# A change to a kernel

A Trainium2 kernel in raw Bass. Each change is traced through the code before it is run; then its result is given, and at the end why.

## The inputs

From the reference program:

~~~python
kernel_name = 'mk_xattn_ffn_d1_seqx_r4_36ae3f'
~~~

The reference program's inputs, by name, type and shape:

~~~text
x: float32 [4, 512, 512]
ctx_512: float32 [4, 512, 128]
L0_xattn_W0: float32 [8, 128, 64]
L0_xattn_a_self0: float32 [8, 64]
L0_xattn_a_neigh0: float32 [8, 64]
L0_xattn_b0: float32 [8, 64]
L0_xattn_W1: float32 [8, 512, 64]
L0_xattn_a_self1: float32 [8, 64]
L0_xattn_a_neigh1: float32 [8, 64]
L0_xattn_b1: float32 [8, 64]
L0_ffn_w_gating: float32 [2, 512, 2048]
L0_ffn_w_linear: float32 [2048, 512]
~~~

## The kernel

This version passes the check below. Parts that the changes do not touch are left out, as marked.

~~~python
from contextlib import ExitStack
import concourse.bass as bass
from concourse import mybir
P = 128
F32 = mybir.dt.float32
BF16 = mybir.dt.bfloat16
FP8 = mybir.dt.float8e4
U32 = mybir.dt.uint32
I32 = mybir.dt.int32
RADD = bass.bass_isa.ReduceOp.add
RMAX = bass.bass_isa.ReduceOp.max
ALU = mybir.AluOpType
ACT = mybir.ActivationFunctionType
AX = mybir.AxisListType
LRELU_ALPHA = 0.2
MASK_VAL = -1e10
LN_EPS = 1e-5
# ... lines 18 to 23 left out
    def add(self, k=1):
        self.n += k
        return self.base + self.n
def dense_program(nc, T):
    x, ctx_in, out = T["x"], T["ctx"], T["out"]
    B, N, D = x.shape
    FI = ctx_in.shape[2]
    H, _, O = T["W0"].shape
    HID = T["wg"].shape[2]
    NT = N // P
    KD = D // P
    HB = HID // P
    assert H * O == D and FI == P and N == 512 and D == 512
    with ExitStack() as st:
        def sb(name, shape, dt=F32):
            return st.enter_context(nc.sbuf_tensor("d_" + name, shape, dt))
        def ps(name, shape, dt=F32):
            return st.enter_context(nc.psum_tensor("d_" + name, shape, dt))
        def sem(name):
            return st.enter_context(nc.semaphore("d_" + name))
        ident = sb("ident", [P, P])
        ident_b = sb("ident_b", [P, P], BF16)
        ones8 = sb("ones8", [H, P])
        W = [sb("W0", [P, 1, D]), sb("W1", [P, KD, D])]
# ... lines 48 to 50 left out
        w_gating = sb("w_gating", [P, 2 * KD, HID], BF16)
        w_linear = sb("w_linear", [P, HB, D], BF16)
        x_t = sb("x_t", [P, NT, D])
        ctx_t = sb("ctx_t", [P, NT, FI])
# ... lines 55 to 76 left out
        gate16 = sb("gate16", [P, N], BF16)
        gelu16 = sb("gelu16", [P, N], BF16)
        up16 = sb("up16", [P, N], BF16)
        act16 = sb("act16", [P, N], BF16)
        acts = sb("acts", [P, HB, N], BF16)
# ... lines 82 to 120 left out
        gate16_ready = sem("gate16_ready")
        gelu_ready = sem("gelu_ready")
        acts_ready = sem("acts_ready")
        fvec = sem("fvec")
        down_ready = sem("down_ready")
        out_ready = sem("out_ready")
        STAGES = 2 * KD + HB // KD
        stage = work[:, :, :].rearrange("p a b -> p (a b)")
# ... lines 129 to 265 left out
        def _(dve):
# ... lines 267 to 277 left out
                    def step(ins):
                        ins.then_inc(vec, 1)
                        dve.wait_ge(vec, count.add())
# ... lines 281 to 285 left out
            with dve.Fori(0, B) as b:
                count = Count(b * VEC_N + 3 * STAGES)
                def step(ins):
                    ins.then_inc(vec, 1)
                    dve.wait_ge(vec, count.add())
                def spacer():
                    V.memset(stat[:, 7:8], 0.0)
                def moments(src, n):
                    for t in range(NT):
                        last = V.bn_stats(bn6[:, t, :], src[:, t, :])
                    step(last)
                    spacer()
                    for t in range(NT):
                        last = V.bn_aggr(mv[:, t, :], bn6[:, t, :])
                    step(last)
                    V.tensor_scalar(std[:, :], mv[:, :, 1], LN_EPS, None, ALU.add).then_inc(var_ready, 1)
                    dve.wait_ge(std_ready, b * 2 + n)
                    step(V.reciprocal(rstd[:, :], std[:, :]))
# ... lines 304 to 311 left out
                for l in range(2):
# ... lines 313 to 323 left out
                    V.tensor_copy(attn_nT[:, :], ps_bc[0:H, :]).then_inc(vec, 1)
                    attn_nT_written = count.add()
                    with dve.Fori(0, H) as h:
                        j = b * (2 * H) + h + l * H
                        hcount = Count(j * HVEC_N)
                        def hstep(ins):
                            ins.then_inc(hvec, 1)
                            dve.wait_ge(hvec, hcount.add())
                        dve.wait_ge(vec, attn_nT_written)
                        V.tensor_scalar(attn_nT1[:, :], attn_nT[:, :], ident[0:H, bass.ds(h, 1)], None,
                                        ALU.mult).then_inc(row_picked, 1)
                        dve.wait_ge(row_spread, j + 1)
                        for t in range(NT):
# ... lines 337 to 342 left out
                            V.tensor_scalar(stat[:, 0:1], stat[:, 2:3], -1.0, None, ALU.mult).then_inc(max_ready, 1)
# ... lines 344 to 350 left out
                    for t in range(NT):
                        last = V.tensor_tensor(gat[:, t, :], gat[:, t, :], bias[:, l, :], ALU.add)
# ... lines 353 to 355 left out
                    last = V.scalar_tensor_tensor(out=gat[:, :, :], in0=work[:, :, :], scalar=-1.0, in1=gat[:, :, :],
                                                  op0=ALU.add, op1=ALU.max)
                    if l == 0:
                        last.then_inc(hidden_ready, 1)
# ... lines 360 to 365 left out
                for t in range(NT):
                    last = V.tensor_scalar(xq8[:, t, :], x_t[:, t, :], mv[:, t, 0:1], rstd[:, t:t + 1],
# ... lines 368 to 371 left out
                with dve.Fori(0, HB) as hb:
                    f = b * HB + hb
                    fcount = Count(f * FVEC_N)
                    def fstep(ins):
                        ins.then_inc(fvec, 1)
                        dve.wait_ge(fvec, fcount.add())
                    dve.wait_ge(gate_ready, b * HB + hb + 1)
                    V.tensor_copy(gate16[:, :], ps_big[:, 0, :]).then_inc(gate16_ready, 1)
                    fstep(V.tensor_copy(up16[:, :], ps_big[:, 1, :]))
                    dve.wait_ge(gelu_ready, f + 1)
                    fstep(V.tensor_tensor(act16[:, :], gelu16[:, :], up16[:, :], ALU.mult))
                    quantise(acts[:, bass.ds(hb, 1), :], act16[:, :], e1[:, :], e2[:, :], fstep).then_inc(acts_ready, 1)
                    fstep(V.tensor_copy(stat[:, 5:6], mv[:, 0, 0:1]))
                    assert fcount.n == FVEC_N
                dve.wait_ge(down_ready, b + 1)
                dve.wait_ge(stored, b * 16)
                for t in range(NT):
                    step(V.tensor_copy(y16[:, :], ps_big[:, t, :]))
                    ins = V.tensor_tensor(out_t[:, t, :], x_t[:, t, :], y16[:, :], ALU.add)
                    if t < NT - 1:
                        step(ins)
                ins.then_inc(out_ready, 1)
                assert count.n == VEC_N
def fast_program(nc, T, bad_flag):
    x, ctx_in, out = T["x"], T["ctx"], T["out"]
    B, N, D = x.shape
    FI = ctx_in.shape[2]
    H, _, O = T["W0"].shape
    HID = T["wg"].shape[2]
    NT, KD, HB = N // P, D // P, HID // P
# ... lines 402 to 407 stand in the diff
        def sem(name):
            return st.enter_context(nc.semaphore("f_" + name))
        ident = sb("ident", [P, P])
        ident_b = sb("ident_b", [P, P], BF16)
        ones = sb("ones", [P, 1])
        x_t = sb("x_t", [P, B * NT, D])
        top8 = sb("top8", [P, B * NT, 8])
# ... lines 415 to 421 stand in the diff
        bias0 = sb("bias0", [P, KD])
        bias1 = sb("bias1", [P, D])
        h_T = sb("h_T", [P, 2, KD, N])
# ... lines 425 to 430 stand in the diff
        std0 = sb("std0", [P, B * NT])
        bn1 = sb("bn1", [P, B * NT, 6])
        mv1 = sb("mv1", [P, B * NT, 2])
        var1 = sb("var1", [P, B * NT])
        std1 = sb("std1", [P, B * NT])
        rstd1 = sb("rstd1", [P, B * NT])
        xq8 = sb("xq8", [P, NT, D], FP8)
# ... lines 438 to 458 stand in the diff
        row = sb("row", [P, 4, B * NT])
# ... lines 460 to 470 stand in the diff
        bias_loaded = sem("bias_loaded")
        late_loaded = sem("late_loaded")
        stage_loaded = [sem(f"stage_loaded{i}") for i in range(RING)]
        consts_zero = sem("consts_zero")
        ident_ready = sem("ident_ready")
        vec = sem("vec")
        src1_ready = sem("src1_ready")
# ... lines 478 to 485 stand in the diff
        std0_ready = sem("std0_ready")
        var_ready = sem("var_ready")
# ... lines 488 to 542 stand in the diff
                    ins = sp.dma_start(stage[:, i % RING, :].rearrange("p (k n) -> p k n", k=KD), wl_dram[i - 2 * KD])
                ins.then_inc(stage_loaded[i % RING], 16)
            for l in range(2):
                for s, name in enumerate(("as", "an")):
                    sp.dma_start(a_vec[:, s, l, :],
# ... lines 548 to 554 stand in the diff
        def _(pool):
            G = nc.gpsimd
            G.memset(ones[:, :], 1.0).then_inc(consts_zero, 1)
            G.memset(ident[:, :], 0.0).then_inc(consts_zero, 1)
            pool.wait_ge(consts_zero, 2)
            G.affine_select(out=ident[:, :], in_=ident[:, :], compare_op=ALU.not_equal, fill=1.0,
# ... lines 561 to 592 stand in the diff
                    pool.wait_ge(prod_used, s)
# ... lines 594 to 635 stand in the diff
                            mm = pe.matmul(dst[:, :], h_T[:, b % 2, k, t * P:(t + 1) * P], W1[:, k, :],
                                           start=(k == 0), stop=(k == KD - 1))
                        mm.then_inc(ready, 1)
                elif kind == "X":
                    pe.wait_ge(xqb_ready, b + 1)
                    for k in range(KD):
                        dst, ready = take((step, k))
                        for t in range(NT):
                            mm = pe.transpose(dst[:, :].bitcast(BF16)[:, t * P:(t + 1) * P],
# ... lines 645 to 713 stand in the diff
                    act.wait_ge(var0_ready, 1)
                    S.activation(std0[:, :], var0[:, :], ACT.Sqrt).then_inc(std0_ready, 1)
                act.wait_ge(var_ready, b + 1)
                S.activation(std1[:, b * NT:(b + 1) * NT], var1[:, b * NT:(b + 1) * NT], ACT.Sqrt).then_inc(std_ready, 1)
            def widen(b):
# ... lines 719 to 725 stand in the diff
                    for k in range(KD):
                        exp_part((step, k), bias0[:, k:k + 1])
# ... lines 728 to 751 stand in the diff
            count = Count(0)
            done = {}
            def did(name, ins):
                ins.then_inc(vec, 1)
                done[name] = count.add()
            def after(*names):
                dve.wait_ge(vec, max(done[n] for n in names))
# ... lines 759 to 781 stand in the diff
                        tile = (f"D{b}", s)
                        n = ELU[tile]
                        dve.wait_ge(exp_ready, n + 1)
# ... lines 785 to 802 stand in the diff
                        did(("min", n), V.tensor_scalar(e[:, n % DE, :], e[:, n % DE, :], 1.0, -1.0, ALU.min, ALU.add))
                    if 2 <= s < NT + 2:
# ... lines 805 to 821 stand in the diff
                    ins = V.bn_aggr(mv1[:, t, :], bn1[:, t, :])
                step(ins)
                V.tensor_scalar(var1[:, b * NT:(b + 1) * NT], mv1[:, b * NT:(b + 1) * NT, 1], LN_EPS, None,
                                ALU.add).then_inc(var_ready, 1)
            def normalise(b):
                dve.wait_ge(std_ready, b + 1)
                step(V.reciprocal(rstd1[:, b * NT:(b + 1) * NT], std1[:, b * NT:(b + 1) * NT]))
                if b:
                    dve.wait_ge(xqb_ready, b)
                for t in range(NT):
                    i = b * NT + t
                    ins = V.tensor_scalar(xq8[:, t, :], x_t[:, i, :], mv1[:, i, 0:1], rstd1[:, i:i + 1],
# ... lines 834 to 864 stand in the diff
                dve.wait_ge(bounds_reduced, 3)
                dve.wait_ge(std0_ready, 1)
                s = [small[:, 8 * i:8 * i + 1] for i in range(8)]
                step(V.tensor_reduce(small[:, 2:4], bound_all[:, :, 0, :], AX.X, ALU.max))
                step(V.tensor_tensor(s[1], small[:, 2:3], small[:, 3:4], ALU.add))
                step(V.tensor_reduce(row[:, 0:1, :].rearrange("p a (s h) -> p (a s) h", s=2),
# ... lines 871 to 877 stand in the diff
                step(V.scalar_tensor_tensor(out=s[6], in0=s[2], scalar=s[4], in1=s[5], op0=ALU.mult, op1=ALU.add))
                step(V.tensor_scalar(s[7], s[6], 2.0 * 1.01, 200.0 + ROUNDING, ALU.mult, ALU.add))
                step(V.reciprocal(row[:, 0, :], std0[:, :]))
                step(V.tensor_tensor(row[:, 1, :], top8[:, :, 0], top8[:, :, 1], ALU.subtract))
                step(V.tensor_tensor(row[:, 1, :], row[:, 1, :], row[:, 0, :], ALU.mult))
                step(V.tensor_tensor(row[:, 2, :], top8[:, :, 0], mv0[:, :, 0], ALU.subtract))
                step(V.tensor_tensor(row[:, 2, :], row[:, 2, :], row[:, 0, :], ALU.mult))
                step(V.tensor_scalar(row[:, 2, :], row[:, 2, :], ROUNDING, s[7], ALU.mult, ALU.add))
                step(V.tensor_scalar(row[:, 1, :], row[:, 1, :], -0.999 * MASK_VAL, None, ALU.mult))
# ... lines 887 to 903 stand in the diff
        bad_flag = st.enter_context(nc.sbuf_tensor("bad_flag", [P, 2], I32))
        fast_program(nc, T, bad_flag)
        redo = nc.values_load(bad_flag[0:1, 0:1], min_val=0, max_val=1)
# ... lines 907 to 915 left out
def kernel(**inputs):
# ... lines 917 to 922 left out
    for short, name in _INS.items():
        a = _np.ascontiguousarray(inputs[name])
        arrays[f"in_{name}_dram"] = a
        T[short] = nc.dram_tensor(f"in_{name}_dram", a.shape, _mybir.dt.from_np(a.dtype), kind="ExternalInput").ap()
    T["out"] = nc.dram_tensor("out_dram", inputs["x"].shape, _mybir.dt.float32, kind="ExternalOutput").ap()
# ... lines 928 to 930 left out
~~~

## The check

Each version is built for the chip and then run in the instruction-level simulator with its race detector on. The run must end, and the outputs must be finite and agree with the reference within bounds. A version can fail by a data race, a semaphore race, a deadlock, NaN or inf, wrong values, a read of memory that it has not written, or a refusal by the build. The simulator fills memory that was never written with NaN and refuses most reads of bytes that still belong to an earlier tile.

## Change 1, to the kernel above

~~~diff
--- before.py
+++ after.py
@@ -402,6 +402,7 @@
     NP = 2 * KD + HB // KD
     RING = 3
     DE = 4
+    BANKS = 4
     with ExitStack() as st:
         def sb(name, shape, dt=F32):
             return st.enter_context(nc.sbuf_tensor("f_" + name, shape, dt))
@@ -415,7 +416,7 @@
         at8 = sb("at8", [P, B * NT, 8], U32)
         src1 = sb("src1", [P, B * NT], U32)
         src2 = sb("src2", [P, B * NT], U32)
-        ctx_g = sb("ctx_g", [P, B * NT, FI])
+        ctx_t = sb("ctx_t", [P, B * NT, FI])
         ctx_T = sb("ctx_T", [P, 2, N])
         W0 = sb("W0", [P, D])
         W1 = sb("W1", [P, KD, D])
@@ -425,6 +426,7 @@
         y = sb("y", [P, DE, N])
         e = sb("e", [P, DE, N])
         g = sb("g", [P, DE, N])
+        g_src = sb("g_src", [P, NT, N])
         bn0 = sb("bn0", [P, B * NT, 6])
         mv0 = sb("mv0", [P, B * NT, 2])
         var0 = sb("var0", [P, B * NT])
@@ -438,21 +440,24 @@
         xqb = sb("xqb", [P, NT, D], BF16)
         x_T = sb("x_T", [P, 2, KD, N], BF16)
         stage = sb("stage", [P, RING, HID])
-        square = sb("square", [P, HID], BF16)
         w_gating = sb("w_gating", [P, 2 * KD, HID], FP8)
         w_linear = sb("w_linear", [P, HB, D], FP8)
-        gelu = sb("gelu", [P, 2, N], BF16)
+        gate16 = sb("gate16", [P, 2, N], BF16)
+        gelu16 = sb("gelu16", [P, 2, N], BF16)
+        up16 = sb("up16", [P, 3, N], BF16)
+        act16 = sb("act16", [P, 2, N], BF16)
         acts = sb("acts", [P, 2, HB, N], FP8)
         a_vec = sb("a_vec", [P, 2, 2, D])
-        prod = sb("prod", [P, 1 + KD, D])
         score_w = sb("score_w", [P, 2, 1 + KD, H])
-        w0_abs = sb("w0_abs", [P, D])
-        ctx_all = prod[:, :, :].rearrange("p a b -> p (a b)")[:, 0:NT * B * FI]
+        spare = stage[:, :, :].rearrange("p a b -> p (a b)")
+        prod = spare[:, 0:(1 + KD) * D].rearrange("p (c d) -> p c d", d=D)
+        w0_abs = spare[:, (1 + KD) * D:(2 + KD) * D]
+        w0_sum = spare[:, (2 + KD) * D:(3 + KD) * D]
+        square = spare[:, (3 + KD) * D:(3 + KD) * D + HID // 2].bitcast(BF16)
         w_sumsq = sb("w_sumsq", [P, NP])
         out_sum = sb("out_sum", [P, B * NT])
         bound = sb("bound", [P, 2 * (1 + KD) * H])
         bound_all = sb("bound_all", [P, 2, 1 + KD, H])
-        w0_sum = sb("w0_sum", [P, D])
         peak = sb("peak", [P, 2])
         peak_all = sb("peak_all", [P, 2])
         small = sb("small", [P, 64])
@@ -460,11 +465,11 @@
         ok = sb("ok", [P, 2 * B * NT + NP])
         ok_min = sb("ok_min", [P, 1])
         bad = sb("bad", [P, 1])
-        gat_ps = [st.enter_context(nc.psum_tensor(f"f_gat{i}", [P, 512], F32)) for i in range(2)]
+        bank_ps = [st.enter_context(nc.psum_tensor(f"f_bank{i}", [P, 512], F32)) for i in range(BANKS)]
         gate_ps = [st.enter_context(nc.psum_tensor(f"f_gate{i}", [P, 512], F32)) for i in range(2)]
         up_ps = [st.enter_context(nc.psum_tensor(f"f_up{i}", [P, 512], F32)) for i in range(2)]
-        down_ps = [st.enter_context(nc.psum_tensor(f"f_down{i}", [P, 512], F32)) for i in range(2)]
         src_table = nc.dram_tensor("f_src_table", [B * N, 1], U32).ap()
+        g_table = nc.dram_tensor("f_g_table", [B * N, D], F32).ap()
         x_loaded = [sem(f"x_loaded{b}") for b in range(B)]
         W0_loaded = sem("W0_loaded")
         W1_loaded = sem("W1_loaded")
@@ -478,8 +483,11 @@
         table_written = [sem(f"table_written{b}") for b in range(B)]
         src2_loaded = [sem(f"src2_loaded{b}") for b in range(B)]
         ctx_loaded = [sem(f"ctx_loaded{b}") for b in range(B)]
-        gat_ready = [sem(f"gat_ready{i}") for i in range(2)]
-        gat_free = [sem(f"gat_free{i}") for i in range(2)]
+        g_written = [sem(f"g_written{i}") for i in range(DE)]
+        g_gathered = [sem(f"g_gathered{b}") for b in range(B)]
+        g_used = sem("g_used")
+        filled = [sem(f"filled{i}") for i in range(BANKS)]
+        drained = [sem(f"drained{i}") for i in range(BANKS)]
         exp_ready = sem("exp_ready")
         elu_done = sem("elu_done")
         var0_ready = sem("var0_ready")
@@ -488,55 +496,73 @@
         std_ready = sem("std_ready")
         xq_ready = sem("xq_ready")
         xqb_ready = sem("xqb_ready")
-        w_cast = sem("w_cast")
+        w_cast = {engine: sem(f"w_cast_{engine}") for engine in ("act", "dve", "pool")}
         w_squared = sem("w_squared")
         gate_up_ready = sem("gate_up_ready")
+        gate16_ready = sem("gate16_ready")
         gelu_ready = sem("gelu_ready")
+        up16_ready = sem("up16_ready")
+        act16_ready = sem("act16_ready")
         act_ready = sem("act_ready")
-        down_ready = sem("down_ready")
-        out_ready = sem("out_ready")
         stored = sem("stored")
         prod_ready = sem("prod_ready")
         prod_used = sem("prod_used")
-        ctx_all_loaded = sem("ctx_all_loaded")
         bound_ready = sem("bound_ready")
         bounds_reduced = sem("bounds_reduced")
         bad_ready = sem("bad_ready")
         bad_summed = sem("bad_summed")
         flag_ready = sem("flag_ready")
-        PLAN = ["C0", "C1", "D0", "D1", "E0", "C2", "D2", "E1", "X0", "C3", "D3", "U0", "E2", "X1",
-                "N0", "U1", "E3", "X2", "N1", "U2", "X3", "N2", "U3", "N3"]
-        tiles = [(s, i) for s in PLAN if s[0] in "CDEX" for i in range({"C": 1, "D": KD, "E": NT, "X": KD}[s[0]])]
-        GAT = {tile: (n % 2, n // 2 + 1) for n, tile in enumerate(tiles)}
+        PLAN = ["C0", "D0", "C1", "D1", "E0", "C2", "D2", "E1", "C3", "D3", "E2", "X0", "U0", "E3", "X1",
+                "U1", "N0", "X2", "U2", "N1", "X3", "U3", "N2", "N3"]
+        tiles = [(s, i) for s in PLAN if s[0] != "U" for i in range({"C": 1, "D": KD, "E": NT, "X": KD, "N": NT}[s[0]])]
+        BANK = {tile: (n % BANKS, n // BANKS + 1) for n, tile in enumerate(tiles)}
         ELU_TILES = [t for t in tiles if t[0][0] in "DE"]
         ELU = {tile: n for n, tile in enumerate(ELU_TILES)}
         E_COUNT = {tile: n + 1 for n, tile in enumerate(t for t in tiles if t[0][0] == "E")}
-        ACT_PLAN = ["C0", "C1", "D0", "W", "D1", "W", "E0", "S0", "C2", "D2", "W", "Q0", "E1", "S1", "X0", "C3", "D3",
-                    "W", "Q1", "U0", "E2", "S2", "X1", "Q2", "U1", "E3", "S3", "X2", "Q3", "U2", "X3", "U3"]
-        DVE_PLAN = ["D0", "D1", "E0", "D2", "L0", "E1", "D3", "L1", "U0", "E2", "N0", "L2", "U1", "F0", "E3", "N1", "L3",
-                    "U2", "N2", "G0", "U3", "N3"]
+        ACT_PLAN = ["C0", "D0", "C1", "D1", "E0", "K0", "K1", "C2", "D2", "E1", "K3", "K4", "C3", "D3", "S0", "E2",
+                    "K6", "K7", "Q0", "S1", "X0", "Q1", "U0", "S2", "E3", "X1", "Q2", "U1", "S3", "W0", "W1", "W2", "W3",
+                    "X2", "Q3", "U2", "W4", "W5", "W6", "W7", "X3", "U3", "W8", "W9", "W10", "W11"]
+        DVE_PLAN = [("D0",), ("D1",), ("E0", "A0", "A1", "A2", "A3", "B0"), ("D2",),
+                    ("E1", "A4", "A5", "A6", "A7", "K2", "B1"), ("D3",), ("R0",), ("L0",),
+                    ("E2", "A8", "A9", "A10", "A11", "K5", "B2"), ("R1",), ("L1",), ("U0",), ("R2",), ("L2",),
+                    ("E3", "A12", "A13", "A14", "A15", "B3"), ("U1",), ("N0", "R3"), ("L3",), ("U2",),
+                    ("N1", "F0", "F1", "F2"), ("U3",), ("N2", "G0"), ("N3",)]
+        CASTER = {i: "pool" if i >= 2 * KD else "dve" if i in (2, 5) else "act" for i in range(NP)}
+        E_ORDER = [s for s in PLAN if s[0] == "E"]
+        def wait_cast(engine, i):
+            engine.wait_ge(w_cast[CASTER[i]], sum(CASTER[j] == CASTER[i] for j in range(i + 1)))
+        def cast_into(i):
+            return w_gating[:, i, :] if i < 2 * KD else \
+                w_linear[:, (i - 2 * KD) * KD:(i - 2 * KD + 1) * KD, :].rearrange("p a b -> p (a b)")
         block = st.enter_context(nc.Block())
         @block.sync
         def _(sp):
-            sp.dma_start(x_t[:, 0:NT, :], x[0].rearrange("(t p) d -> p t d", p=P)).then_inc(x_loaded[0], 16)
-            sp.dma_start(x_t[:, NT:2 * NT, :], x[1].rearrange("(t p) d -> p t d", p=P)).then_inc(x_loaded[1], 16)
+            def load_ctx(b):
+                sp.dma_start(ctx_t[:, b * NT:(b + 1) * NT, :],
+                             ctx_in[b].rearrange("(t p) f -> p t f", p=P)).then_inc(ctx_loaded[b], 16)
+            def load_x(b):
+                sp.dma_start(x_t[:, b * NT:(b + 1) * NT, :],
+                             x[b].rearrange("(t p) d -> p t d", p=P)).then_inc(x_loaded[b], 16)
+            load_ctx(0)
             sp.dma_start(W0[:, :].rearrange("p (h o) -> p h o", h=H),
                          T["W0"].rearrange("h f o -> f h o")).then_inc(W0_loaded, 16)
-            for b in range(2, B):
-                sp.dma_start(x_t[:, b * NT:(b + 1) * NT, :],
-                             x[b].rearrange("(t p) d -> p t d", p=P)).then_inc(x_loaded[b], 16)
             sp.dma_start(bias0[:, :], T["b0"].rearrange("h o -> (h o)").rearrange("(k p) -> p k", p=P),
                          allow_slow_non_contiguous=True).then_inc(bias_loaded, 16)
             sp.dma_start(bias1[:, :], T["b1"].rearrange("h o -> (h o)").partition_broadcast(P)).then_inc(bias_loaded, 16)
+            load_ctx(1)
             for k in range(KD):
                 sp.dma_start(W1[:, k, :].rearrange("p (h o) -> p h o", h=H),
                              T["W1"][:, k * P:(k + 1) * P, :].rearrange("h f o -> f h o")).then_inc(W1_loaded, 16)
+            load_x(0)
+            for b in range(2, B):
+                load_ctx(b)
             wg_dram = T["wg"].rearrange("g (k p) n -> (g k) p n", p=P)
             wl_dram = T["wl"].rearrange("(c k p) n -> c p k n", p=P, k=KD)
             for i in range(NP):
                 if i >= RING:
-                    sp.wait_ge(w_cast, i - RING + 1)
-                    sp.wait_ge(w_squared, i - RING + 1)
+                    wait_cast(sp, i - RING)
+                if i in (1, 3, 7):
+                    load_x({1: 1, 3: 2, 7: 3}[i])
                 if i < 2 * KD:
                     ins = sp.dma_start(stage[:, i % RING, :], wg_dram[i])
                 else:
@@ -548,7 +574,8 @@
                                  T[f"{name}{l}"].rearrange("h o -> (h o)").partition_broadcast(P)).then_inc(late_loaded, 16)
             for b in range(B):
                 for t in range(NT):
-                    sp.wait_ge(out_ready, b * NT + t + 1)
+                    bank, n = BANK[(f"N{b}", t)]
+                    sp.wait_ge(drained[bank], n)
                     sp.dma_start(out[b, t * P:(t + 1) * P, :], x_t[:, b * NT + t, :]).then_inc(stored, 16)
             sp.wait_ge(stored, 16 * B * NT)
         @block.gpsimd
@@ -561,32 +588,39 @@
                             base=0, pattern=[[-1, P]], channel_multiplier=1).then_inc(ident_ready, 1)
             pool.wait_ge(ident_ready, 1)
             G.tensor_copy(ident_b[:, :], ident[:, :]).then_inc(ident_ready, 1)
-            ctx_rows = ctx_in.rearrange("b n f -> (b n) f")
+            def write(b):
+                for t in range(NT):
+                    n = E_COUNT[(f"E{b}", t)]
+                    pool.wait_ge(elu_done, n)
+                    i = ELU[(f"E{b}", t)] % DE
+                    pool.dma_start(g_table[b * N + t * P:b * N + (t + 1) * P, :], g[:, i, :]).then_inc(g_written[i], 16)
             def compose(b):
+                pool.wait_ge(src1_ready, b + 1)
+                pool.dma_start(src_table[b * N:(b + 1) * N, :].rearrange("(t p) o -> p (t o)", p=P),
+                               src1[:, b * NT:(b + 1) * NT], allow_slow_non_contiguous=True).then_inc(table_written[b], 16)
                 pool.wait_ge(table_written[b], 16)
                 for t in range(b * NT, (b + 1) * NT):
                     G.indirect_dma_start(src2[:, t:t + 1], None, src_table,
                                          bass.IndirectOffsetOnAxis(ap=src1[:, t:t + 1], axis=0)).then_inc(src2_loaded[b], 16)
             def gather(b):
                 pool.wait_ge(src2_loaded[b], 16 * NT)
-                for t in range(b * NT, (b + 1) * NT):
-                    G.indirect_dma_start(ctx_g[:, t, :], None, ctx_rows,
-                                         bass.IndirectOffsetOnAxis(ap=src2[:, t:t + 1], axis=0)).then_inc(ctx_loaded[b], 16)
+                for t in range(NT):
+                    pool.wait_ge(g_written[ELU[(f"E{b}", t)] % DE], 16 * (b + 1))
+                if b:
+                    pool.wait_ge(g_used, b * NT)
+                for t in range(NT):
+                    G.indirect_dma_start(g_src[:, t, :], None, g_table,
+                                         bass.IndirectOffsetOnAxis(ap=src2[:, b * NT + t:b * NT + t + 1], axis=0)).then_inc(g_gathered[b], 16)
             def cast(i):
                 pool.wait_ge(stage_loaded[i % RING], 16 * (i // RING + 1))
-                dst = w_gating[:, i, :] if i < 2 * KD else \
-                    w_linear[:, (i - 2 * KD) * KD:(i - 2 * KD + 1) * KD, :].rearrange("p a b -> p (a b)")
-                G.tensor_copy(dst, stage[:, i % RING, :], saturate=False).then_inc(w_cast, 1)
-            compose(0)
-            compose(1)
-            gather(0)
-            gather(1)
-            compose(2)
-            compose(3)
-            gather(2)
-            gather(3)
-            for i in range(NP):
-                cast(i)
+                G.tensor_copy(cast_into(i), stage[:, i % RING, :], saturate=False).then_inc(w_cast["pool"], 1)
+            for b in range(B):
+                if b == B - 1:
+                    for i in range(2 * KD, NP):
+                        cast(i)
+                write(b)
+                compose(b)
+                gather(b)
             pool.wait_ge(late_loaded, 16 * 4)
             for s in range(2):
                 if s:
@@ -594,42 +628,40 @@
                 for c in range(1 + KD):
                     w = W0[:, :] if c == 0 else W1[:, c - 1, :]
                     G.tensor_tensor(prod[:, c, :], w, a_vec[:, s, min(c, 1), :], ALU.mult).then_inc(prod_ready, 1)
-            pool.wait_ge(prod_used, 2)
-            pool.dma_start(ctx_all.rearrange("p (t f) -> p t f", f=FI),
-                           ctx_rows.rearrange("(t p) f -> p t f", p=P)).then_inc(ctx_all_loaded, 16)
             pool.wait_ge(bound_ready, 3)
             G.partition_all_reduce(bound_all[:, :, :, :].rearrange("p s c h -> p (s c h)"), bound[:, :], P, RADD).then_inc(bounds_reduced, 1)
-            G.partition_all_reduce(w0_sum[:, :], w0_abs[:, :], P, RADD).then_inc(bounds_reduced, 1)
+            G.partition_all_reduce(w0_sum, w0_abs, P, RADD).then_inc(bounds_reduced, 1)
             G.partition_all_reduce(peak_all[:, :], peak[:, :], P, RMAX).then_inc(bounds_reduced, 1)
         @block.tensor
         def _(pe):
             def take(tile):
-                bank, n = GAT[tile]
+                bank, n = BANK[tile]
                 if n > 1:
-                    pe.wait_ge(gat_free[bank], n - 1)
-                return gat_ps[bank], gat_ready[bank]
+                    pe.wait_ge(drained[bank], n - 1)
+                return bank_ps[bank], filled[bank]
+            def wait_drained(*of):
+                for tile in of:
+                    bank, n = BANK[tile]
+                    pe.wait_ge(drained[bank], n)
             pe.wait_ge(ident_ready, 2)
             for step in PLAN:
                 kind, b = step[0], int(step[1])
                 if kind == "C":
-                    pe.wait_ge(ctx_loaded[b], 16 * NT)
+                    pe.wait_ge(ctx_loaded[b], 16)
                     dst, ready = take((step, 0))
                     for t in range(NT):
-                        mm = pe.transpose(dst[:, t * P:(t + 1) * P], ctx_g[:, b * NT + t, :], ident[:, :])
+                        mm = pe.transpose(dst[:, t * P:(t + 1) * P], ctx_t[:, b * NT + t, :], ident[:, :])
                     mm.then_inc(ready, 1)
                 elif kind == "D":
                     pe.wait_ge(W0_loaded, 16)
-                    bank, n = GAT[(f"C{b}", 0)]
-                    pe.wait_ge(gat_free[bank], n)
+                    wait_drained((f"C{b}", 0))
                     for k in range(KD):
                         dst, ready = take((step, k))
                         pe.matmul(dst[:, :], W0[:, k * P:(k + 1) * P], ctx_T[:, b % 2, :],
                                   start=True, stop=True).then_inc(ready, 1)
                 elif kind == "E":
                     pe.wait_ge(W1_loaded, 16 * KD)
-                    for k in range(KD - 2, KD):
-                        bank, n = GAT[(f"D{b}", k)]
-                        pe.wait_ge(gat_free[bank], n)
+                    wait_drained(*((f"D{b}", k) for k in range(KD)))
                     for t in range(NT):
                         dst, ready = take((step, t))
                         for k in range(KD):
@@ -645,69 +677,65 @@
                                               xqb[:, t, k * P:(k + 1) * P], ident_b[:, :])
                         mm.then_inc(ready, 1)
                 elif kind == "U":
-                    for k in range(KD - 2, KD):
-                        bank, n = GAT[(f"X{b}", k)]
-                        pe.wait_ge(gat_free[bank], n)
-                    pe.wait_ge(w_cast, 2 * KD)
+                    wait_drained(*((f"X{b}", k) for k in range(KD)))
+                    for i in range(2 * KD):
+                        if b == 0:
+                            wait_cast(pe, i)
                     for hb in range(HB):
                         i = b * HB + hb
                         if i >= 2:
-                            pe.wait_ge(act_ready, i - 1)
+                            pe.wait_ge(gate16_ready, i - 1)
+                            pe.wait_ge(up16_ready, i - 1)
                         for dst, first in ((gate_ps[i % 2], 0), (up_ps[i % 2], KD)):
                             for k in range(KD):
                                 mm = pe.matmul(dst[:, :], w_gating[:, first + k, hb * P:(hb + 1) * P],
                                                x_T[:, b % 2, k, :], start=(k == 0), stop=(k == KD - 1))
                         mm.then_inc(gate_up_ready, 1)
                 else:
-                    pe.wait_ge(w_cast, NP)
+                    wait_cast(pe, NP - 1)
                     pe.wait_ge(act_ready, HB * (b + 1))
                     for t in range(NT):
-                        i = b * NT + t
-                        if i >= 2:
-                            pe.wait_ge(out_ready, i - 1)
+                        dst, ready = take((step, t))
                         for k in range(HB):
-                            mm = pe.matmul(down_ps[i % 2][:, :], acts[:, b % 2, k, t * P:(t + 1) * P], w_linear[:, k, :],
+                            mm = pe.matmul(dst[:, :], acts[:, b % 2, k, t * P:(t + 1) * P], w_linear[:, k, :],
                                            start=(k == 0), stop=(k == HB - 1))
-                        mm.then_inc(down_ready, 1)
+                        mm.then_inc(ready, 1)
             pe.wait_ge(bad_ready, 1)
-            pe.matmul(gat_ps[0][0:1, 0:1], bad[:, 0:1], ones[:, 0:1], start=True, stop=True).then_inc(bad_summed, 1)
+            pe.matmul(gate_ps[0][0:1, 0:1], bad[:, 0:1], ones[:, 0:1], start=True, stop=True).then_inc(bad_summed, 1)
         @block.scalar
         def _(act):
             S = nc.scalar
             def full(tile):
-                bank, n = GAT[tile]
-                act.wait_ge(gat_ready[bank], n)
-                return gat_ps[bank], gat_free[bank]
-            squares = iter(range(NP))
-            def square_next():
-                i = next(squares, None)
-                if i is not None:
-                    if i:
-                        act.wait_ge(w_squared, i)
-                    act.wait_ge(stage_loaded[i % RING], 16 * (i // RING + 1))
-                    S.activation(square[:, :], stage[:, i % RING, :], ACT.Square,
-                                 accum_out=w_sumsq[:, i:i + 1]).then_inc(w_squared, 1)
+                bank, n = BANK[tile]
+                act.wait_ge(filled[bank], n)
+                return bank_ps[bank], drained[bank]
+            def cast(i):
+                act.wait_ge(stage_loaded[i % RING], 16 * (i // RING + 1))
+                S.activation(cast_into(i), stage[:, i % RING, :], ACT.Copy, saturate=False).then_inc(w_cast["act"], 1)
+            def square_piece(i):
+                if i:
+                    act.wait_ge(w_squared, i)
+                else:
+                    for j in range(NP):
+                        wait_cast(act, j)
+                S.activation(square, cast_into(i), ACT.Square, accum_out=w_sumsq[:, i:i + 1]).then_inc(w_squared, 1)
             def c_part(b):
                 src, free = full((f"C{b}", 0))
                 S.copy(ctx_T[:, b % 2, :], src[:, :]).then_inc(free, 1)
-            for b in range(B):
-                act.wait_ge(src1_ready, b + 1)
-                act.dma_start(src_table[b * N:(b + 1) * N, :].rearrange("(t p) o -> p (t o)", p=P),
-                              src1[:, b * NT:(b + 1) * NT], allow_slow_non_contiguous=True).then_inc(table_written[b], 16)
             act.wait_ge(bias_loaded, 32)
             def exp_part(tile, bias_ap=None):
                 n = ELU[tile]
                 if n >= DE:
                     last = ELU_TILES[n - DE]
                     if last[0][0] == "D":
-                        act.wait_ge(gat_free[GAT[last][0]], GAT[last][1])
+                        act.wait_ge(drained[BANK[last][0]], BANK[last][1])
                     else:
                         act.wait_ge(elu_done, E_COUNT[last])
                 if bias_ap is not None:
                     src, _ = full(tile)
                     S.activation(e[:, n % DE, :], src[:, :], ACT.Exp, bias=bias_ap).then_inc(exp_ready, 1)
                 else:
-                    act.wait_ge(gat_free[GAT[tile][0]], GAT[tile][1])
+                    act.wait_ge(drained[BANK[tile][0]], BANK[tile][1])
                     S.activation(e[:, n % DE, :], y[:, n % DE, :], ACT.Exp).then_inc(exp_ready, 1)
             def sqrt_part(b):
                 if b == B - 1:
@@ -719,7 +747,7 @@
                 act.wait_ge(xq_ready, b + 1)
                 S.copy(xqb[:, :, :], xq8[:, :, :]).then_inc(xqb_ready, 1)
             for step in ACT_PLAN:
-                kind, b = step[0], int(step[1:] or 0)
+                kind, b = step[0], int(step[1:])
                 if kind == "C":
                     c_part(b)
                 elif kind == "D":
@@ -728,24 +756,32 @@
                 elif kind == "E":
                     for t in range(NT):
                         exp_part((step, t))
-                        square_next()
                 elif kind == "S":
                     sqrt_part(b)
                 elif kind == "Q":
                     widen(b)
+                elif kind == "K":
+                    cast(b)
                 elif kind == "W":
-                    square_next()
+                    square_piece(b)
                 elif kind == "X":
                     for k in range(KD):
                         src, free = full((step, k))
                         S.copy(x_T[:, b % 2, k, :], src[:, :].bitcast(BF16)[:, 0:N]).then_inc(free, 1)
                 else:
-                    for hb in range(HB):
-                        i = b * HB + hb
-                        act.wait_ge(gate_up_ready, i + 1)
-                        if i >= 2:
-                            act.wait_ge(act_ready, i - 1)
-                        S.activation(gelu[:, i % 2, :], gate_ps[i % 2][:, :], ACT.Gelu_apprx_tanh).then_inc(gelu_ready, 1)
+                    for hb in range(HB + 1):
+                        if hb < HB:
+                            i = b * HB + hb
+                            act.wait_ge(gate_up_ready, i + 1)
+                            if i >= 2:
+                                act.wait_ge(gelu_ready, i - 1)
+                            S.copy(gate16[:, i % 2, :], gate_ps[i % 2][:, :]).then_inc(gate16_ready, 1)
+                        if hb >= 1:
+                            i = b * HB + hb - 1
+                            act.wait_ge(gate16_ready, i + 1)
+                            if i >= 2:
+                                act.wait_ge(act16_ready, i - 1)
+                            S.activation(gelu16[:, i % 2, :], gate16[:, i % 2, :], ACT.Gelu_apprx_tanh).then_inc(gelu_ready, 1)
         @block.vector
         def _(dve):
             V = nc.vector
@@ -759,23 +795,27 @@
             def step(ins):
                 did("step", ins)
                 after("step")
-            for b in range(B):
+            def largest(t):
+                b = t // NT
                 dve.wait_ge(x_loaded[b], 16)
+                step(V.max(top8[:, t, :], x_t[:, t, :]))
+                ins = V.max_index(at8[:, t, :], top8[:, t, :], x_t[:, t, :])
+                if t % NT == NT - 1:
+                    step(ins)
+                    V.tensor_scalar(src1[:, b * NT:(b + 1) * NT], at8[:, b * NT:(b + 1) * NT, 0], float(b * N),
+                                    float(b * N + N - 1), ALU.add, ALU.min).then_inc(src1_ready, 1)
+            def moments(b):
                 for t in range(b * NT, (b + 1) * NT):
-                    did(("max", t), V.max(top8[:, t, :], x_t[:, t, :]))
+                    ins = V.bn_stats(bn0[:, t, :], x_t[:, t, :])
+                step(ins)
                 for t in range(b * NT, (b + 1) * NT):
-                    after(("max", t))
-                    ins = V.max_index(at8[:, t, :], top8[:, t, :], x_t[:, t, :])
-                step(ins)
-                V.tensor_scalar(src1[:, b * NT:(b + 1) * NT], at8[:, b * NT:(b + 1) * NT, 0], float(b * N),
-                                float(b * N + N - 1), ALU.add, ALU.min).then_inc(src1_ready, 1)
-            for t in range(B * NT):
-                ins = V.bn_stats(bn0[:, t, :], x_t[:, t, :])
-            step(ins)
-            for t in range(B * NT):
-                ins = V.bn_aggr(mv0[:, t, :], bn0[:, t, :])
-            step(ins)
-            V.tensor_scalar(var0[:, :], mv0[:, :, 1], LN_EPS, None, ALU.add).then_inc(var0_ready, 1)
+                    ins = V.bn_aggr(mv0[:, t, :], bn0[:, t, :])
+                if b == B - 1:
+                    step(ins)
+                    V.tensor_scalar(var0[:, :], mv0[:, :, 1], LN_EPS, None, ALU.add).then_inc(var0_ready, 1)
+            def cast(i):
+                dve.wait_ge(stage_loaded[i % RING], 16 * (i // RING + 1))
+                V.tensor_copy(cast_into(i), stage[:, i % RING, :], saturate=False).then_inc(w_cast["dve"], 1)
             def layer0(b):
                 for s in range(KD + 1):
                     if s < KD:
@@ -785,18 +825,18 @@
                         did(("min", n), V.tensor_scalar(e[:, n % DE, :], e[:, n % DE, :], 1.0, -1.0, ALU.min, ALU.add))
                     if s >= 1:
                         tile = (f"D{b}", s - 1)
-                        n, (bank, _) = ELU[tile], GAT[tile]
+                        n, (bank, _) = ELU[tile], BANK[tile]
                         after(("min", n))
-                        V.scalar_tensor_tensor(out=h_T[:, b % 2, s - 1, :], in0=gat_ps[bank][:, :],
+                        V.scalar_tensor_tensor(out=h_T[:, b % 2, s - 1, :], in0=bank_ps[bank][:, :],
                                                scalar=bias0[:, s - 1:s], in1=e[:, n % DE, :],
-                                               op0=ALU.add, op1=ALU.max).then_inc(gat_free[bank], 1)
-            def layer1(b):
-                for s in range(NT + 4):
+                                               op0=ALU.add, op1=ALU.max).then_inc(drained[bank], 1)
+            def layer1(b, fill):
+                for s in range(max(NT + 2, len(fill))):
                     if s < NT:
                         tile = (f"E{b}", s)
-                        n, (bank, count_) = ELU[tile], GAT[tile]
-                        dve.wait_ge(gat_ready[bank], count_)
-                        V.tensor_tensor(y[:, n % DE, :], gat_ps[bank][:, :], bias1[:, :], ALU.add).then_inc(gat_free[bank], 1)
+                        n, (bank, taken) = ELU[tile], BANK[tile]
+                        dve.wait_ge(filled[bank], taken)
+                        V.tensor_tensor(y[:, n % DE, :], bank_ps[bank][:, :], bias1[:, :], ALU.add).then_inc(drained[bank], 1)
                     if 1 <= s < NT + 1:
                         n = ELU[(f"E{b}", s - 1)]
                         dve.wait_ge(exp_ready, n + 1)
@@ -805,17 +845,22 @@
                         tile = (f"E{b}", s - 2)
                         n = ELU[tile]
                         after(("min", n))
-                        dve.wait_ge(gat_free[GAT[tile][0]], GAT[tile][1])
+                        dve.wait_ge(drained[BANK[tile][0]], BANK[tile][1])
+                        if b:
+                            dve.wait_ge(g_written[n % DE], 16 * b)
                         V.scalar_tensor_tensor(out=g[:, n % DE, :], in0=y[:, n % DE, :], scalar=0.0,
                                                in1=e[:, n % DE, :], op0=ALU.max, op1=ALU.add).then_inc(elu_done, 1)
-                    if 3 <= s < NT + 3:
-                        tile = (f"E{b}", s - 3)
-                        n, t = ELU[tile], b * NT + s - 3
-                        dve.wait_ge(elu_done, E_COUNT[tile])
-                        did(("x", t), V.tensor_tensor(x_t[:, t, :], x_t[:, t, :], g[:, n % DE, :], ALU.add))
-                    if s >= 4:
-                        t = b * NT + s - 4
-                        after(("x", t))
+                    if s < len(fill):
+                        run(fill[s])
+            def residual(b):
+                dve.wait_ge(g_gathered[b], 16 * NT)
+                for s in range(NT + 1):
+                    if s < NT:
+                        t = b * NT + s
+                        V.tensor_tensor(x_t[:, t, :], x_t[:, t, :], g_src[:, s, :], ALU.add).then_inc(g_used, 1)
+                    if s >= 1:
+                        t = b * NT + s - 1
+                        dve.wait_ge(g_used, t + 1)
                         did(("bn", t), V.bn_stats(bn1[:, t, :], x_t[:, t, :]))
                 after(("bn", b * NT + NT - 1))
                 for t in range(b * NT, (b + 1) * NT):
@@ -834,31 +879,50 @@
                                           ALU.subtract, ALU.mult, saturate=False)
                 ins.then_inc(xq_ready, 1)
             def activations(b):
-                for hb in range(HB):
-                    i = b * HB + hb
-                    dve.wait_ge(gelu_ready, i + 1)
-                    V.tensor_tensor(acts[:, b % 2, hb, :], up_ps[i % 2][:, :], gelu[:, i % 2, :], ALU.mult,
-                                    saturate=False).then_inc(act_ready, 1)
-            def output(b):
-                for t in range(b * NT, (b + 1) * NT):
-                    dve.wait_ge(down_ready, t + 1)
-                    V.scalar_tensor_tensor(out=x_t[:, t, :], in0=down_ps[t % 2][:, :], scalar=1.0, in1=x_t[:, t, :],
-                                           op0=ALU.mult, op1=ALU.add, accum_out=out_sum[:, t:t + 1]).then_inc(out_ready, 1)
-            def score_weights():
-                for s in range(2):
-                    dve.wait_ge(prod_ready, (1 + KD) * (s + 1))
-                    for c in range(1 + KD):
-                        ins = V.tensor_reduce(score_w[:, s, c, :], prod[:, c, :].rearrange("p (h o) -> p h o", h=H),
-                                              AX.X, ALU.add)
-                    ins.then_inc(prod_used, 1)
+                for s in range(HB + 2):
+                    if s < HB:
+                        i = b * HB + s
+                        dve.wait_ge(gate_up_ready, i + 1)
+                        if i >= 3:
+                            dve.wait_ge(act16_ready, i - 2)
+                        V.tensor_copy(up16[:, i % 3, :], up_ps[i % 2][:, :]).then_inc(up16_ready, 1)
+                    if 1 <= s < HB + 1:
+                        i = b * HB + s - 1
+                        dve.wait_ge(gelu_ready, i + 1)
+                        dve.wait_ge(up16_ready, i + 1)
+                        if i >= 2:
+                            dve.wait_ge(act_ready, i - 1)
+                        V.tensor_tensor(act16[:, i % 2, :], up16[:, i % 3, :], gelu16[:, i % 2, :],
+                                        ALU.mult).then_inc(act16_ready, 1)
+                    if s >= 2:
+                        i = b * HB + s - 2
+                        dve.wait_ge(act16_ready, i + 1)
+                        V.tensor_copy(acts[:, b % 2, s - 2, :], act16[:, i % 2, :], saturate=False).then_inc(act_ready, 1)
+            out_count = {}
+            def output(b, fill):
+                for s in range(NT):
+                    t = b * NT + s
+                    bank, taken = BANK[(f"N{b}", s)]
+                    dve.wait_ge(filled[bank], taken)
+                    V.scalar_tensor_tensor(out=x_t[:, t, :], in0=bank_ps[bank][:, :], scalar=1.0, in1=x_t[:, t, :],
+                                           op0=ALU.mult, op1=ALU.add, accum_out=out_sum[:, t:t + 1]).then_inc(drained[bank], 1)
+                    if s < len(fill):
+                        run(fill[s])
+            def score_weights(s):
+                dve.wait_ge(prod_ready, (1 + KD) * (s + 1))
+                for c in range(1 + KD):
+                    ins = V.tensor_reduce(score_w[:, s, c, :], prod[:, c, :].rearrange("p (h o) -> p h o", h=H),
+                                          AX.X, ALU.add)
+                ins.then_inc(prod_used, 1)
+            def peaks():
                 dve.wait_ge(prod_used, 2)
                 flat = score_w[:, :, :, :].rearrange("p s c h -> p (s c h)")
                 V.scalar_tensor_tensor(out=bound[:, :], in0=flat, scalar=-1.0, in1=flat,
                                        op0=ALU.mult, op1=ALU.max).then_inc(bound_ready, 1)
-                V.scalar_tensor_tensor(out=w0_abs[:, :], in0=W0[:, :], scalar=-1.0, in1=W0[:, :],
+                V.scalar_tensor_tensor(out=w0_abs, in0=W0[:, :], scalar=-1.0, in1=W0[:, :],
                                        op0=ALU.mult, op1=ALU.max).then_inc(bound_ready, 1)
-                dve.wait_ge(ctx_all_loaded, 16)
-                V.tensor_reduce(peak[:, 0:1], ctx_all, AX.X, ALU.max, apply_absolute_value=True)
+                V.tensor_reduce(peak[:, 0:1], ctx_t[:, :, :].rearrange("p t f -> p (t f)"), AX.X, ALU.max,
+                                apply_absolute_value=True)
                 V.tensor_reduce(peak[:, 1:2], bias0[:, :], AX.X, ALU.max, apply_absolute_value=True).then_inc(bound_ready, 1)
             def check_rows():
                 rows = B * NT
@@ -871,7 +935,7 @@
                                      bound_all[:, :, 1:, :].rearrange("p s c h -> p s h c"), AX.X, ALU.add))
                 step(V.tensor_reduce(small[:, 4:6], row[:, 0:1, :].rearrange("p a (s h) -> p (a s) h", s=2), AX.X, ALU.max))
                 step(V.tensor_tensor(s[2], small[:, 4:5], small[:, 5:6], ALU.add))
-                step(V.tensor_reduce(s[3], w0_sum[:, :], AX.X, ALU.max))
+                step(V.tensor_reduce(s[3], w0_sum, AX.X, ALU.max))
                 step(V.tensor_scalar(s[4], s[3], peak_all[:, 0:1], peak_all[:, 1:2], ALU.mult, ALU.add))
                 step(V.tensor_scalar(s[4], s[4], 1.0, None, ALU.max))
                 step(V.tensor_tensor(s[5], s[1], peak_all[:, 0:1], ALU.mult))
@@ -887,17 +951,41 @@
                 step(V.tensor_tensor(ok[:, 0:rows], row[:, 1, :], row[:, 2, :], ALU.is_gt))
                 dve.wait_ge(w_squared, NP)
                 step(V.tensor_scalar(ok[:, rows:rows + NP], w_sumsq[:, :], 0.99 * 240.0 ** 2, None, ALU.is_lt))
-            for name in DVE_PLAN:
-                kind, b = name[0], int(name[1])
-                {"D": layer0, "E": layer1, "L": normalise, "U": activations, "N": output,
-                 "F": lambda _: score_weights(), "G": lambda _: check_rows()}[kind](b)
-            dve.wait_ge(out_ready, B * NT)
+            def run(name, fill=()):
+                kind, b = name[0], int(name[1:])
+                if kind == "A":
+                    largest(b)
+                elif kind == "B":
+                    moments(b)
+                elif kind == "K":
+                    cast(b)
+                elif kind == "D":
+                    layer0(b)
+                elif kind == "E":
+                    layer1(b, fill)
+                elif kind == "R":
+                    residual(b)
+                elif kind == "L":
+                    normalise(b)
+                elif kind == "U":
+                    activations(b)
+                elif kind == "N":
+                    output(b, fill)
+                elif kind == "F":
+                    score_weights(b) if b < 2 else peaks()
+                else:
+                    check_rows()
+            for name, *fill in DVE_PLAN:
+                run(name, fill)
+            for s in range(NT):
+                bank, taken = BANK[(f"N{B - 1}", s)]
+                dve.wait_ge(drained[bank], taken)
             step(V.tensor_tensor(row[:, 3, :], out_sum[:, :], out_sum[:, :], ALU.subtract))
             step(V.tensor_scalar(ok[:, B * NT + NP:], row[:, 3, :], 0.0, None, ALU.is_equal))
             step(V.tensor_reduce(ok_min[:, :], ok[:, :], AX.X, ALU.min))
             V.tensor_scalar(bad[:, :], ok_min[:, :], -1.0, 1.0, ALU.mult, ALU.add).then_inc(bad_ready, 1)
             dve.wait_ge(bad_summed, 1)
-            V.tensor_scalar(bad_flag[0:1, 0:1], gat_ps[0][0:1, 0:1], 1.0, None, ALU.min).then_inc(flag_ready, 1)
+            V.tensor_scalar(bad_flag[0:1, 0:1], gate_ps[0][0:1, 0:1], 1.0, None, ALU.min).then_inc(flag_ready, 1)
             dve.wait_ge(flag_ready, 1)
 def program(nc, T):
     with ExitStack() as st:
~~~

### Trace

**Step 1, the hunks in order.**
- `BANKS = 4`; `ctx_g` becomes `ctx_t`; `g_src` is added.
- `square`, `prod`, `w0_abs`, `w0_sum` become views of `stage`; `gelu` is split into `gate16`, `gelu16`, `up16` (3 slots), `act16`.
- PSUM: `gat_ps` 2 and `down_ps` 2 become `bank_ps` 4. DRAM `g_table` is new.
- Semaphores: `g_written[DE]`, `g_gathered[B]`, `g_used`, `filled`/`drained` per bank, `w_cast` per engine, `gate16_ready`, `up16_ready`, `act16_ready`. New plans and `CASTER`.
- sync: straight ctx loads, x loads interleaved, stage waits on casts only, stores wait on `drained`.
- gpsimd: `write`, `compose`, `gather` of layer output, casts 8 to 11, no `ctx_all` load.
- tensor: `take` over 4 banks, all tiles but U.
- scalar: casts K, squares W on cast weights, two-stage gelu.
- vector: `largest`, `moments`, `cast` as fills, `residual`, three-stage activations, output over shared banks.

**Step 2, space.** The plans give B=4, NT=4, KD=4, NP=12, so HB=16 and HID=2048. Added per partition: `g_src` 8192, `gate16` 2048, `gelu16` 2048, `up16` 3072, `act16` 2048 = 17408. Removed: `square` 4096, `gelu` 2048, `prod` 10240, `w0_abs` 2048, `w0_sum` 2048 = 20480. The total falls by 3072 bytes. `ctx_t` has `ctx_g`'s shape. PSUM is 4+2+2 = 8 banks, against 2+2+2+2.

**Step 3, the stage views.** Slots are [0,2048), [2048,4096), [4096,6144) words. `prod` is [0,2560), `w0_abs` [2560,3072), `w0_sum` [3072,3584), `square` [3584,4608), which is 2048 bf16 elements. They are disjoint and end inside 6144. Can `square` hit a live weight piece? `square_piece(0)` runs `wait_cast(act, j)` for all 12; the thresholds are act 6, dve 2, pool 4. Every load has therefore landed and been read. Can `prod` hit one? Its last readers in slots 0 and 1 are Pool casts 9 and 10, earlier on the same engine, each partition served by the same core; ACT's casts 6 and 7 preceded loads 9 and 10 by `wait_cast(sp, i - RING)`. `w0_abs` is written by DVE after `prod_used` 2, hence after `prod_ready`, which Pool raises after its casts. The new alias is covered.

**Step 4, loading.** Load 3 waits act 1 (cast 0), load 5 waits dve 1 (cast 2), load 8 waits dve 2 (cast 5), load 11 waits pool 1 (cast 8). Each `stage_loaded[i % 3]` has one load in flight, since cast i-3 waited for load i-3. The removed `w_squared` wait guarded squares of `stage`; squares now read `cast_into(i)`.

**Step 5, bank rotation.** Tile numbers: C0 0, D0 1-4, C1 5, D1 6-9, E0 10-13, C2 14, D2 15-18, E1 19-22, C3 23, D3 24-27, E2 28-31, X0 32-35, E3 36-39, X1 40-43, N0 44-47, down to N3 64-67. ACT drains C and X, DVE drains D, E and N, all on `drained[bank]`. Might two drains be unordered? Fill n waits `drained >= n-1`, and drain n waits `filled >= n`, so they alternate. Tile 14 (C2, bank 2, n=4) waits 3, met by E0's first tile (10). Tile 18 (D2's last, bank 2) waits C2's drain by ACT. Stores wait the N tile's own count, incremented by the instruction that writes `x_t`.

**Step 6, double buffers.** `ctx_T[0]` is rewritten by C2, which is filled after D0 on PE; C3 comes after D1. `h_T[0]` is rewritten by D2 after E0, `h_T[1]` by D3 after E1. The Trainium skill says matmuls complete in program order, so a `filled` count covers older reads. `x_T[0]`: X2 follows U0. `xqb`: Q1 follows X0 on ACT, Q2 follows X1, Q3 follows X2. `acts[0]`: DVE runs N0 before U2, and N1 before U3. All closed.

**Step 7, g path.** The ELU numbers of E0, E1, E2, E3 start at 8, 16, 24, 28, so the slot is t every time. `write(b)` waits `elu_done`, then increments `g_written[t]` by 16; DVE overwrites `g` after `g_written >= 16*b` (16 for E1, 48 for E3). `gather(b)` waits 16*(b+1) on all four slots, `src2_loaded` 64 and `g_used >= 4b`. Could gather(0) still read `g_table` while write(1) stores? Indices are clipped by `float(b * N + N - 1)`, so batch 0 reads rows 0 to 511 and write(1) stores 512 to 1023: disjoint. `residual` waits `g_gathered[b]` 64, four complete DMAs. Layers are row-wise, so gathering the ELU output by `src2` equals computing on gathered context.

**Step 8, activations.** i=2: PE waits `gate16_ready` 1 and `up16_ready` 1, so both banks of i=0 are read. `gate16` slot 0 waits `gelu_ready` 1. `gelu16` for i=2 waits `act16_ready` 1. `up16` for i=3 waits `act16_ready` 1, the reader of slot 0. `act16` for i=2 waits `act_ready` 1, issued at s=2, before its own turn at s=3. At i=16, `up16` waits `act16_ready` 14, reached inside batch 0. Last, i=63: `up16` waits 61 and act16 61 was issued at s=14, one before s=15. No cycle.

**Step 9, deadlock across plans.** DVE E0 with A0-A3 raises `src1_ready` 1; Pool finishes gather(0). DVE D3, R0 raise `var_ready` 1; ACT S0 answers; L0. gather(1) wants `g_used` 4, from R0. E2 wants `g_written` 32, raised before gather(1). K5 (DVE) needs load 5, gated by cast 2, run in E1. PE U0 needs act cast 6: K7 stands before Q0 on ACT. L1 wants S1, after Q0. L2 wants S2, after ACT U0, whose DVE partner precedes R2. PE N0 wants Pool casts 8-11, after gather(2), whose `g_used` 8 came from R1. R3 inside N0 wants gather(3), needing `g_used` 12 from R2 and E3. L3 wants S3, after ACT U1. W0 follows S3, and all casts are done. F0 wants `prod_ready` 5; Pool is past gather(3). G0 inside N2 wants `w_squared` 12: W8-W11 follow ACT U3, and DVE U3 precedes N2. It runs out.

**Step 10, other reads.** `peaks` reads `ctx_t` with no direct wait; PE waited every `ctx_loaded[b]` and DVE waited PE's later `filled`. Pool's `W0`/`W1` reads follow `elu_done`, itself after PE's load waits. `var0` is made in `moments(3)` after `step(ins)`, over all of `mv0`; B0 to B3 all precede their residuals. The final matmul on `gate_ps[0]` follows ACT's last read through `gelu_ready` 64 and DVE. `peak` keeps its `bound_ready` wait, and the final flag chain its waits on `bad_ready`, `bad_summed` and `flag_ready`. Pool touches no PSUM.

**Step 11, legality.** ACT Copy and DVE copy fp32 to FP8 in SBUF are new. Whether `activation` accepts `saturate=False` is not printed; the Trainium skill does not say. The bf16 roundings of gate, gelu and up match the dense path's `gate16`, `gelu16`, `up16`, `act16`.

**Step 12, weighing.** No fault was found. The riskiest new access is scratch laid over `stage`, closed by `wait_cast(act, j)` and Pool's cast order; next is `g` reuse, closed by `dve.wait_ge(g_written[n % DE], 16 * b)`. The remaining doubt is the `saturate` argument and the detector's view of indirect reads. The forecast is that the version should pass.

Verdict before the run: it passes the check (chance of passing: 86 in 100).

### Result

The version failed with a data race.

~~~text
RaceCondition: Single-core race (core 0)
WRITE(f_stage) without proper synchronization with prior op READ(f_stage) which is Pool instruction #50, but this WRITE is only synchronized with Pool instructions through #49.
Prior Instruction I-260 :  PL TensorCopy wait:S[f_stage_loaded0]>=64 out=[dt.float8e4@f_w_linear_set+2048:[[8192, 128], [1, 2048]]] in=[dt.float32@f_stage_set:[[6144, 128], [1, 2048]]]  update:S[f_w_cast_pool]++1
Current Instruction I-307 :  PL TensorTensor wait:S[f_late_loaded]>=64 out=[dt.float32@f_stage_set:[[6144, 128], [1, 512]]] in=[dt.float32@f_W0_set:[[512, 128], [1, 512]], dt.float32@f_a_vec_set:[[2048, 128], [1, 512]]] op=AluOpType.mult  update:S[f_prod_ready]++1
~~~

## Trying a fix

The prior line is Pool instruction #50: `stage_loaded0` >= 64 is 16*(9//3+1), so it is `cast(9)`, reading all 2048 words of slot 0. The current line is the first `prod` multiply, writing words 0 to 511 of that slot. The change made `prod` a view of `stage`; this set off the fault. Pool's coverage ends at #49, which fits `cast(8)`: load 11 waits for its count, and `cast(11)` waits for load 11. Nothing waits for casts 9 to 11, and `late_loaded` concerns only `a_vec`. Step 3 took engine order as enough. The repair must wait for Pool's fourth cast before `prod`; that also covers `cast(10)` under slot 1, then `w0_abs` through `prod_ready` and `w0_sum` on Pool. `square` already waits for every cast.

~~~diff
--- before.py
+++ after.py
@@ -623,4 +623,5 @@
                 gather(b)
             pool.wait_ge(late_loaded, 16 * 4)
+            wait_cast(pool, NP - 1)
             for s in range(2):
                 if s:
~~~

`wait_cast(pool, NP - 1)` waits for `w_cast["pool"]` >= 4, and Pool raises it in casts 8 to 11, all issued earlier in its own stream. No later increment exists, so the count is exact and no cycle is added. The wait covers slots 0 and 1 before any scratch write by Pool, and before DVE's write through `prod_ready`. The remaining risk is a second fault that the early stop hid, perhaps in the final checks; the recounted waits there hold. Chance of passing: 87 in 100.

The patched version passed the check.

The run confirms that the wait ends the reported race and that no second fault follows; it was not run on a chip. "Nothing waits for casts 9 to 11" is too wide: ScalarE and PE wait for all four Pool casts; what was missing was a wait on Pool that covers casts 9 and 10. `prod` ends in slot 1, so a count of 3 would cover it, though that was not run; the fourth also orders `cast(11)`, whose slot no Pool or DVE scratch touches.

## Why change 1 failed

The deciding rule comes from the message: a Pool write over bytes that an earlier Pool instruction read needs a wait that covers that read or an explicit drain, even on one queue. Before the change `prod` was its own buffer, so casts and products shared no bytes. The Trainium skill's GPSIMD page says a core starts the next instruction after its own share. Both operands start at partition 0 and span 128, so each core meets only its own partitions, in order; only the checker objects. For this pair the chip already had the order, and the patch supplies the wait that the check demands.

The trace in hindsight. Step 3 visited the exact pair and closed it wrongly. It said that the last readers in slots 0 and 1 are "Pool casts 9 and 10, earlier on the same engine, each partition served by the same core". That describes the chip, but the forecast was about the check, and it took the race detector to accept queue order on Pool without testing this.

The printed code gave a warning: it writes `pool.wait_ge(consts_zero, 2)` and `pool.wait_ge(ident_ready, 1)` between Pool instructions that touch `ident`. Several Pool waits stand between the casts and the first `G.tensor_tensor(prod[:, c, :]`, in `write(3)`, `compose(3)` and `gather(3)`. Tracing each to its source would have shown that none covers casts 9 and 10.

Step 3 closed `w0_abs` through `prod_ready`. That conclusion holds; PE's `wait_cast(pe, NP - 1)` also precedes the `filled` counts that DVE waits for before `peaks`.

Step 8 has a slip: `act16_ready` 61 comes from i=60, issued at s=13, not s=14; the conclusion is unaffected. Step 11 doubted `saturate=False` on `activation`; the patched version passed with it. Step 12 named the right access, but closed it by `wait_cast(act, j)`, which does not order Pool's first `prod` write, and by "Pool's cast order", which repeats the error of step 3.

To carry over. When scratch is laid over a buffer that the same Pool queue read earlier, find the semaphore wait, direct or through other engines, or the explicit drain, that covers the last Pool read of those bytes before the first Pool write to them. Matching cores may keep the chip safe, but this check still demands a wait or an explicit drain.
